# A change to a kernel

A Trainium2 kernel in raw Bass. Each change is traced through the code before it is run; then its result is given, and at the end why.

## The inputs

From the reference program:

~~~python
kernel_name = 'mk_xattn_ffn_d4_seqx_r4_5b1764'
~~~

The reference program's inputs, by name, type and shape:

~~~text
x: float32 [2, 1024, 256]
ctx_1024: float32 [2, 77, 256]
fside_Bx16xSxS2_0: float32 [2, 16, 1024, 77]
mask_SxS_bc0: bool [1024, 1024]
mask_BxS2_bf1: bool [2, 77]
mask_Bx1xSxS2_bk1: bool [2, 1, 1024, 77]
mask_Bx1xSxS2_ik1: int32 [2, 1, 1024, 77]
L0_xattn_Wq: float32 [256, 256]
L0_xattn_Wk: float32 [256, 256]
L0_xattn_Wv: float32 [256, 256]
L0_xattn_hist_W: float32 [256, 512]
L0_xattn_hist_b: float32 [512]
L0_xattn_hist_ln_g: float32 [512]
L0_xattn_hist_ln_b: float32 [512]
L0_xattn_ctx_W1: float32 [512, 128]
L0_xattn_ctx_b1: float32 [128]
L0_xattn_ctx_W2: float32 [128, 1]
L0_xattn_ctx_b2: float32 [1]
L0_xattn_kg_W1: float32 [512, 256]
L0_xattn_kg_b1: float32 [256]
L0_xattn_kg_ln_g: float32 [256]
L0_xattn_kg_ln_b: float32 [256]
L0_xattn_kg_W2: float32 [256, 144]
L0_xattn_kg_b2: float32 [144]
L0_xattn_proj_W: float32 [256, 256]
L0_xattn_proj_b: float32 [256]
L0_ffn_w_gate: float32 [768, 256]
L0_ffn_w_up: float32 [768, 256]
L0_ffn_w_down: float32 [256, 768]
L1_xattn_ln_x_g: float32 [256]
L1_xattn_ln_x_b: float32 [256]
L1_xattn_ln_l_g: float32 [256]
L1_xattn_ln_l_b: float32 [256]
L1_xattn_qn_g: float32 [64]
L1_xattn_kn_g: float32 [64]
L1_xattn_Wq: float32 [256, 1024]
L1_xattn_Wkv: float32 [256, 2048]
L1_xattn_Wout: float32 [1024, 256]
L1_xattn_bout: float32 [256]
L1_ffn_gate_w: float32 [256, 8]
L1_ffn_w1: float32 [8, 256, 1024]
L1_ffn_w2: float32 [8, 1024, 256]
L2_xattn_Wq: float32 [256, 256]
L2_xattn_bq: float32 [256]
L2_xattn_Wk: float32 [256, 256]
L2_xattn_bk: float32 [256]
L2_xattn_Wv: float32 [256, 256]
L2_xattn_bv: float32 [256]
L2_xattn_Wo: float32 [256, 256]
L2_xattn_bo: float32 [256]
L2_ffn_Wr: float32 [256, 8]
L2_ffn_br: float32 [8]
L2_ffn_W1: float32 [8, 256, 1024]
L2_ffn_b1: float32 [8, 1024]
L2_ffn_W2: float32 [8, 1024, 256]
L2_ffn_b2: float32 [8, 256]
L3_xattn_Wq: float32 [256, 256]
L3_xattn_bq: float32 [256]
L3_xattn_Wk: float32 [256, 256]
L3_xattn_bk: float32 [256]
L3_xattn_Wv: float32 [256, 256]
L3_xattn_bv: float32 [256]
L3_xattn_Wo: float32 [256, 256]
L3_xattn_bo: float32 [256]
L3_ffn_gate_w: float32 [256, 8]
L3_ffn_w1: float32 [8, 256, 1024]
L3_ffn_b1: float32 [8, 1024]
L3_ffn_w2: float32 [8, 1024, 256]
L3_ffn_b2: float32 [8, 256]
~~~

## The kernel

This version passes the check below. Parts that the changes do not touch are left out, as marked.

~~~python
from contextlib import ExitStack
import concourse.bass as bass
from concourse import mybir
ALU = mybir.AluOpType
ACT = mybir.ActivationFunctionType
F32 = mybir.dt.float32
BF16 = mybir.dt.bfloat16
U8 = mybir.dt.uint8
I32 = mybir.dt.int32
U32 = mybir.dt.uint32
AX_X = mybir.AxisListType.X
RMAX = bass.bass_isa.ReduceOp.max
P = 128
B, S, D = 2, 1024, 256
NCTX = 77
H = 16
HD = D // H
T = B * S
TILES = T // P
TPB = S // P
# ... lines 21 to 24 left out
def chain(eng, sem, base=0):
    done = [0]
    def step(ins):
        done[0] += 1
        ins.then_inc(sem, 1)
        eng.wait_ge(sem, base + done[0])
        return ins
    step.done = done
    return step
# ... lines 34 to 37 left out
    def sb(self, name, shape, dt=F32):
        return self.ctx.enter_context(self.nc.sbuf_tensor(f"{self.tag}_{name}", shape, dt))
    def ps(self, name, shape, dt=F32):
        return self.ctx.enter_context(self.nc.psum_tensor(f"{self.tag}_{name}", shape, dt))
    def sem(self, name):
        made = self.ctx.enter_context(self.nc.semaphore(f"{self.tag}_{name}"))
        self.sems.append(made)
        return made
# ... lines 46 to 61 left out
        st = Stage(nc, ctx, "set")
# ... lines 63 to 95 left out
def layernorm_stage(nc, env, tag, src, dst_tok=None, dst_T=None, ahead=None, ahead_pool=None):
    with ExitStack() as ctx:
        st = Stage(nc, ctx, tag)
        stats = st.sb("stats", [P, TILES, 6])
        mean, var, rstd = (st.sb(n, [P, TILES]) for n in ("mean", "var", "rstd"))
        RING = 4
# ... lines 102 to 106 left out
        both = dst_tok is not None and dst_T is not None
# ... lines 108 to 168 left out
        st = Stage(nc, ctx, tag)
# ... lines 170 to 212 left out
        st = Stage(nc, ctx, "fin")
# ... lines 214 to 221 left out
        sb = lambda name, shape, dt=F32: ctx.enter_context(nc.sbuf_tensor(name, shape, dt))
        self.x = sb("x_res", [P, TILES, D])
        self.ctx_tok = sb("ctx_tok", [P, B, D])
        self.ident = sb("ident", [P, P])
# ... lines 226 to 239 left out
        st = Stage(nc, ctx, tag)
        sb, ps, sem = st.sb, st.ps, st.sem
# ... lines 242 to 252 left out
        aw, one = sb("aw", [1, B, NCTX]), sb("one", [1, B])
# ... lines 254 to 406 left out
F16 = mybir.dt.float16
# ... lines 408 to 457 left out
def project_qkv(nc, env, st, ctx, w, kern_dram, q_dram, k_dram, near_dram, mixed_dram, v, spill, size, mask, other):
# ... lines 459 to 462 left out
    half = H // DC
# ... lines 464 to 466 left out
    near, diag, before = st.sb("near", [P, S]), st.sb("diag", [P, S]), st.sb("before", [P, S + 1])
# ... lines 468 to 472 left out
        st.sem(n) for n in ("loaded", "zeroed", "y_done", "y_evac", "v_done", "v_evac", "stored", "coef_loaded", "ones_set",
                            "ind_lower", "ind_made"))
    begun, mixed, mix_parts, crossed, spills, spill_done, spill_evac = (
        st.sem(n) for n in ("begun", "mixed", "mix_parts", "crossed", "spills", "spill_done", "spill_evac"))
    topped, reduced, scaled, sized, q_halved, q_split, q_stored, halved, split, before_zero = (
        st.sem(n) for n in ("topped", "reduced", "scaled", "sized", "q_halved", "q_split", "q_stored", "halved", "split",
                            "before_zero"))
    mix_stored = [st.sem(f"mix_stored{u}") for u in range(2)]
    given, after, worst = st.sb("given", [P, TPB, S], U8), st.sb("after", [P, TPB, S]), st.sb("worst", [P, 1])
    mask_loaded, after_ones, after_made, differs, found, told_sum, told = (
        st.sem(n) for n in ("mask_loaded", "after_ones", "after_made", "differs", "found", "told_sum", "told"))
# ... lines 484 to 490 left out
        for dst, src in ((wq, "Wq"), (wk, "Wk"), (wv, "Wv")):
# ... lines 492 to 591 left out
    def _(dve):
# ... lines 593 to 618 left out
        step = chain(dve, crossed)
# ... lines 620 to 631 left out
        for i, (b, c, a) in enumerate(mixes):
            row, keys = mix[:, i % 2, :], qk[:, 1, b, c]
# ... lines 634 to 656 left out
def causal_mask(nc, env, st, banks, near_dram, mixed_dram, v, spill, size, oT, sums):
    sb, sem = lambda n, *a: st.sb("tri_" + n, *a), lambda n: st.sem("tri_" + n)
    FEATS = TAP * HD
    TOP = (64, 96)
    ROWS2 = TOP[1] + 1
    BUFS = 4
    GROUP = 4
    PER_ROUND = 2 * GROUP
    ROUNDS = HEADS // PER_ROUND
    SUMS = GROUP * HD
    WIN = P + 1
    EDGES = 4
# ... lines 669 to 671 left out
    before = [sum(len(c) for c in chunks[:j]) for j in range(TPB + 1)]
    CHUNKS = before[-1]
    q11, q2 = sb("q11", [2 * FEATS, BUFS, S], F16), sb("q2", [ROWS2, BUFS, S], F16)
    k12, k1 = sb("k12", [2 * FEATS, BUFS, S], F16), sb("k1", [ROWS2, BUFS, S], F16)
    vg = sb("vg", [P, 2, GROUP, TPB, P])
    own, prev = sb("own", [P, WIN]), sb("prev", [P, WIN])
    later, ident_b, ident_h = sb("later", [P, P], BF16), sb("ident_b", [P, P], BF16), sb("ident_h", [P, P], F16)
    off = sb("off", [P, PER_ROUND, 3, TPB])
    edge, part = sb("edge", [P, EDGES, WIN], F16), sb("part", [P, 2, WIN])
    pT = sb("pT", [P, 2, 2, 512])
    ntop = sb("ntop", [P, TPB])
    top_rows = sb("top_rows", [P, TPB, ROWS2], F16)
# ... lines 684 to 688 left out
    filled, off_ready, edge_part, edge_made, scored, top_ready, split_part, split_ready = (
        sem(n) for n in ("filled", "off_ready", "edge_part", "edge_made", "scored", "top_ready", "split_part", "split_ready"))
    top_turned, top_placed, t_done, t_part, t_edged, exped, weighed, o_evac, tables = (
        sem(n) for n in ("top_turned", "top_placed", "t_done", "t_part", "t_edged", "exped", "weighed", "o_evac", "tables"))
    FILLS = 13
# ... lines 694 to 722 left out
        step = chain(pool, filled)
# ... lines 724 to 726 left out
        for row in TOP:
# ... lines 728 to 732 left out
        step(nc.gpsimd.affine_select(out=later[:], in_=later[:], compare_op=ALU.is_ge, fill=NEG, base=0, pattern=[[-1, P]],
                                     channel_multiplier=1))
# ... lines 735 to 757 left out
    def on_tensor(pe):
        def score(h, r, t):
            u, n, s = r % BUFS, order[t], TPB * h + t
            if t == 0:
                i = h // PER_ROUND if isinstance(h, int) else h_round[0]
                pe.wait_ge(staged[u], (96 * (PER_ROUND // BUFS)) * i + 96 * (r // BUFS + 1))
            if not (isinstance(s, int) and s < 2):
                pe.wait_ge(top_ready, s - 1)
            if t == 1:
                pe.wait_ge(top_placed, h)
            queries = slice(n * P, (n + 1) * P)
            first = max(n * P - 1, 0)
            for a in range(0, (n + 1) * P, 512):
                z = min(a + 512, (n + 1) * P)
                nc.tensor.matmul(s_ps(t)[:, a:z], q11[:, u, queries], k12[:, u, a:z], start=True, stop=z <= first)
            nc.tensor.matmul(s_ps(t)[:, n * P:(n + 1) * P], ident_b[:], later[:], start=False, stop=False)
            pe.wait_ge(edge_made, s + 1)
            for a in range(0, (n + 1) * P, 512):
                lo, hi = max(a, first), min(a + 512, (n + 1) * P)
                if lo < hi:
                    last = nc.tensor.matmul(s_ps(t)[:, lo:hi], ident_h[:], edge[:, t % EDGES, lo - (n * P - 1):hi - (n * P - 1)],
                                            start=False, stop=True)
            last.then_inc(scored, 1)
        def turn_top(h):
            pe.wait_ge(split_ready, h + 1)
            for n in range(TPB):
                last = nc.tensor.matmul(m_ps[0:ROWS2, n * P:(n + 1) * P], top_rows[:, n, :], ident_h[:], start=True, stop=True)
            last.then_inc(top_turned, 1)
        def by_keys(h, r, j):
            u = r % BUFS
            if j == 0:
                pe.wait_ge(top_placed, h + 1)
# ... lines 790 to 797 left out
            last.then_inc(t_done, 1)
# ... lines 799 to 811 left out
        pe.sem_inc(scored, EDGES)
        pe.wait_ge(filled, FILLS)
# ... lines 814 to 816 left out
        def body(i, last):
            for r in range(PER_ROUND):
                h = PER_ROUND * i + r
                more = not (last and r == PER_ROUND - 1)
                def ahead(t):
# ... lines 822 to 838 left out
    def on_vector(dve):
# ... lines 840 to 844 left out
        dve.wait_ge(filled, FILLS)
        def top(h, t):
            n, s = order[t], TPB * h + t
            dve.wait_ge(scored, s + 1 + EDGES)
            if t == 0:
                dve.wait_ge(split_ready, h)
            nc.vector.tensor_reduce(ntop[:, n:n + 1], s_ps(t)[:, 0:(n + 1) * P], AX_X, ALU.max, negate=True).then_inc(top_ready, 1)
        def split(h):
            hi, lo = (top_rows[:, :, row] for row in TOP)
            dve.wait_ge(top_ready, TPB * h + TPB)
            dve.wait_ge(top_turned, h)
            nc.vector.tensor_copy(hi, ntop[:]).then_inc(split_part, 1)
            dve.wait_ge(split_part, h + 1)
            nc.vector.tensor_tensor(lo, ntop[:], hi, ALU.subtract).then_inc(split_ready, 1)
        def take_off(h, r, j):
# ... lines 860 to 862 left out
            flat = t_ps.rearrange("p a n -> p (a n)")
# ... lines 864 to 866 left out
            dve.wait_ge(t_done, s + 1)
# ... lines 868 to 876 left out
        def body(i, last):
# ... lines 878 to 882 left out
            for r in range(PER_ROUND):
                h = PER_ROUND * i + r
                more = not (last and r == PER_ROUND - 1)
# ... lines 886 to 898 left out
    def on_scalar(act):
        nc.scalar.activation(ntop_dummy[:], env.eps[:], ACT.Exp).then_inc(tables, 1)
        act.wait_ge(tables, 1)
        act.wait_ge(filled, FILLS)
        act.sem_inc(exped, 1)
        def place_top(h, r):
            act.wait_ge(top_turned, h + 1)
            nc.scalar.copy(q2[TOP[0]:ROWS2, r % BUFS, :], m_ps[TOP[0]:ROWS2, :]).then_inc(top_placed, 1)
# ... lines 907 to 920 left out
        def keep(i, r, h):
            act.wait_ge(weighed, CHUNKS * h + (CHUNKS + 2))
            rows = slice(r // GROUP * SUMS, (r // GROUP + 1) * SUMS)
            for c in range(2):
                cols = slice(c * 512, (c + 1) * 512)
                for dst, src in ((oT, o_ps[0:SUMS, c, :]), (sums, o_ps[SUMS:P, c, :])):
                    nc.scalar.copy(dst[rows, bass.ds(i, 1), cols].rearrange("p z t -> p (z t)"), src).then_inc(o_evac, 1)
# ... lines 928 to 932 left out
def any_mask(nc, env, st, tag, banks, kern_dram, mask, q_dram, k_dram, v, oT, sums):
    o_dram = nc.dram_tensor(f"{tag}_o", [HEADS, HD, ROWS * WINDOWS], F32).ap()
    sb, sem = lambda n, *a: st.sb("any_" + n, *a), lambda n: st.sem("any_" + n)
    seen, gone = sb("seen", [P, WINDOWS, S], U8), sb("gone", [P, WINDOWS, S], U8)
# ... lines 937 to 949 left out
        sem(n) for n in ("mask_zero", "mask_loaded", "kern_loaded", "mask_ready", "down_made", "staged", "stored",
                         "gathered"))
    band_ready, scored, masked, summed, top_ready, exped, turned, t_evac, o_done, o_ready, padded, tables, taken, banded, band_parts, hidden, inv_ready, normed = (
        sem(n) for n in ("band_ready", "scored", "masked", "summed", "top_ready", "exped", "turned", "t_evac", "o_done",
                         "o_ready", "padded", "tables", "taken", "banded", "band_parts", "hidden", "inv_ready", "normed"))
    def on_sync(sp):
# ... lines 956 to 962 left out
        for dst, at, i, first, last in loads:
            sp.dma_start(dst[at:at + last - first, i, :], m[first:last, :]).then_inc(mask_loaded, 16)
        sp.dma_start(kern[:], kern_dram.rearrange("b (h k) -> (b h) k", h=H).partition_broadcast(P)).then_inc(kern_loaded, 16)
# ... lines 966 to 969 left out
        with sp.Fori(0, HEADS) as g:
            sp.wait_ge(scored, WINDOWS * g)
# ... lines 972 to 977 left out
        sp.dma_start(oT[:], o_dram.rearrange("(i h) d t -> (h d) i t", h=H // DC)[:, :, 0:S]).then_inc(gathered, 16)
# ... lines 979 to 989 left out
    def on_tensor(pe):
        with pe.Fori(0, HEADS) as g:
            pe.wait_ge(staged, 32 * g + 32)
            for i in range(WINDOWS):
# ... lines 994 to 998 left out
                last.then_inc(scored, 1)
# ... lines 1000 to 1015 left out
    def on_vector(dve):
# ... lines 1017 to 1021 left out
        with dve.Fori(0, HEADS) as g:
# ... lines 1023 to 1042 left out
            for i in range(WINDOWS):
                s = WINDOWS * g + i
                dve.wait_ge(scored, s + 1)
# ... lines 1046 to 1051 left out
                nc.vector.tensor_reduce(ntop[:], z[:], AX_X, ALU.max, negate=True).then_inc(top_ready, 1)
# ... lines 1053 to 1059 left out
    def on_scalar(act):
        nc.scalar.activation(total[:], env.eps[:], ACT.Exp).then_inc(tables, 1)
        act.wait_ge(tables, 1)
        with act.Fori(0, HEADS) as g:
            for i in range(WINDOWS):
                s = WINDOWS * g + i
                act.wait_ge(top_ready, s + 1)
# ... lines 1067 to 1111 left out
I = 768
IC = I // P
# ... lines 1114 to 1119 left out
CHUNKS = T // 512
# ... lines 1121 to 1123 left out
        st = Stage(nc, ctx, tag)
# ... lines 1125 to 1139 left out
def quant_weights(nc, env, st, ctx, raw, raw_loaded, wT, wdT):
# ... lines 1141 to 1145 left out
    part = lambda k: raw[:, k * IC * D:(k + 1) * IC * D]
# ... lines 1147 to 1158 left out
    flat = [wT[:, 0].rearrange("p c i -> p (c i)"), wT[:, 1].rearrange("p c i -> p (c i)"), wdT[:].rearrange("p c d -> p (c d)")]
    @block.vector
    def _(dve):
        step = chain(dve, linked)
# ... lines 1163 to 1180 left out
    def _(act):
        for n in range(len(pieces) // 4):
# ... lines 1183 to 1185 left out
            nc.scalar.copy(flat[k][:, at0:at0 + 512], t_ps[:, n % 2, :]).then_inc(evacuated, 1)
def quant_unit(nc, env, st, ctx, xnT, wT, wdT, load_next):
    sb, ps, sem = st.sb, st.ps, st.sem
# ... lines 1189 to 1193 left out
    both = sb("both", [P, 2])
    rnd = sb("rnd", [P, 1])
    h_ps = [ps("h_ps0", [P, T]), ps("h_ps1", [P, T])]
    rnd_set, linked, top_ready, reduced, scale_ready, x_ready = (
        sem(n) for n in ("rnd_set", "linked", "top_ready", "reduced", "scale_ready", "x_ready"))
    h_done, up_evac, gate_evac, topped, g_lifted, g_whole, sig_ready, sig_lifted, sig_whole, gs_ready = (
        sem(n) for n in ("h_done", "up_evac", "gate_evac", "topped", "g_lifted", "g_whole", "sig_ready", "sig_lifted", "sig_whole",
                         "gs_ready"))
    u_lifted, u_whole, gs_lifted, gs_whole, o_ready, o_lifted, o_whole, y_done, added = (
        sem(n) for n in ("u_lifted", "u_whole", "gs_lifted", "gs_whole", "o_ready", "o_lifted", "o_whole", "y_done", "added"))
# ... lines 1204 to 1212 left out
    def _(pool):
        nc.gpsimd.memset(rnd[:], ROUND).then_inc(rnd_set, 1)
        for k in range(5):
            pool.wait_ge(top_ready, k + 1)
            nc.gpsimd.partition_all_reduce(col(amax, k), col(top, k), P, RMAX).then_inc(reduced, 1)
# ... lines 1218 to 1239 left out
    def largest(buf, k, o, done):
        nc.vector.tensor_reduce(tops[:, k - 1, o:o + 1], buf[:, o, :], AX_X, ALU.max, apply_absolute_value=True).then_inc(done, 1)
# ... lines 1242 to 1258 left out
    def _(dve):
        step = chain(dve, linked)
        def send(k, done, count):
            dve.wait_ge(done, count)
            nc.vector.tensor_reduce(col(top, k), tops[:, k - 1, :], AX_X, ALU.max).then_inc(top_ready, 1)
        def scales(k):
            dve.wait_ge(reduced, k + 1)
# ... lines 1266 to 1268 left out
        nc.vector.tensor_reduce(col(top, X), xnT[:].rearrange("p c t -> p (c t)"), AX_X, ALU.max,
                                apply_absolute_value=True).then_inc(top_ready, 1)
        scales(X)
        for n in range(CHUNKS):
            part = xnT[:, :, n * 512:(n + 1) * 512]
            step(nc.vector.tensor_scalar(part, part, col(inv, X), ROUND, ALU.mult, ALU.add))
            step(nc.vector.tensor_scalar(part, part, -ROUND, -QA - 1.0, ALU.add, ALU.max))
            nc.vector.tensor_scalar(part, part, QA, col(scale, X), ALU.min, ALU.mult).then_inc(x_ready, 1)
# ... lines 1277 to 1311 left out
        for n in range(CHUNKS):
            part = gate[:, :, n * 512:(n + 1) * 512]
            dve.wait_ge(o_lifted, n + 1)
            nc.vector.tensor_scalar(part, part, -ROUND, QA, ALU.add, ALU.min).then_inc(o_whole, 1)
# ... lines 1316 to 1324 left out
    def _(act):
        act.wait_ge(rnd_set, 1)
        def lift(buf, k, done):
            nc.scalar.activation(buf, buf, ACT.Identity, bias=rnd[:, 0:1], scale=col(inv, k)).then_inc(done, 1)
# ... lines 1329 to 1349 left out
DH = 64
INNER = H * DH
PAIRS = INNER // P
KT = TPB + 1
KEYS = S + NCTX
KPAD = KT * P
# ... lines 1356 to 1358 left out
class LatentWeights:
    def __init__(self, nc, ctx, args, name):
        st = Stage(nc, ctx, "lw")
        self.wq, self.wkv = st.sb("wq", [P, DC, INNER]), st.sb("wkv", [P, DC, 2 * INNER])
        self.loaded = st.sem("loaded")
        self.sources = ((self.wkv, args[f"{name}_Wkv"]), (self.wq, args[f"{name}_Wq"]))
# ... lines 1365 to 1370 stand in the diff
        st = Stage(nc, ctx, tag)
        sb = st.sb
        p = {n: sb(n, s) for n, s in (("mean", [P, TILES + B]), ("rstd", [P, TILES + B]), ("affine", [P, 4, DC]), ("gain", [P, 1]),
                                       ("gmax", [P, 1]), ("hide_key", [P, B]), ("v_scale", [P, 1]), ("y_scale", [P, 1]))}
        p["wq"], p["wkv"] = weights.wq, weights.wkv
# ... lines 1376 to 1381 stand in the diff
                sti = Stage(nc, inner, f"{tag}b{b}")
                qT, kT = sti.sb("qT", [P, 2, PAIRS, S], F16), sti.sb("kT", [P, 2, PAIRS, KEYS], F16)
                v = sti.sb("v", [P, KT, H, 2 * DH], F16)
                with ExitStack() as deep:
                    latent_project(nc, env, Stage(nc, deep, f"{tag}p{b}"), deep, b, p, qT, kT, v)
                with ExitStack() as deep:
                    latent_attend(nc, env, Stage(nc, deep, f"{tag}a{b}"), deep, b, p, qT, kT, v)
                with ExitStack() as deep:
                    latent_emit(nc, env, Stage(nc, deep, f"{tag}o{b}"), deep, w, b, p, qT)
def latent_norms(nc, env, outer, tag, args, w, p, weights):
    with ExitStack() as ctx:
        st = Stage(nc, ctx, tag + "n")
        stats = st.sb("stats", [P, TILES + B, 6])
        var = st.sb("var", [P, TILES + B])
        mask_in = st.sb("mask_in", [P, B, NCTX], U8)
        wout = st.sb("wout", [P, PAIRS, D])
# ... lines 1398 to 1405 stand in the diff
        block = ctx.enter_context(nc.Block())
        @block.sync
        def _(sp):
            sp.dma_start(wout[:], w("Wout").rearrange("(c p) n -> p c n", p=P)).then_inc(out_loaded, 16)
            for k, n in enumerate(("ln_l_g", "ln_x_g", "ln_l_b", "ln_x_b")):
                sp.dma_start(p["affine"][:, k, :], w(n).rearrange("(c p) -> p c", p=P), allow_slow_non_contiguous=True).then_inc(loaded, 16)
            for i, n in enumerate(("qn_g", "kn_g")):
                sp.dma_start(gains[:, i, :], w(n).partition_broadcast(P)).then_inc(loaded, 16)
            for half in range(2):
                rows = slice(half * DH, (half + 1) * DH)
# ... lines 1416 to 1419 left out
            sp.dma_start(hidden_key[0:NCTX], args["mask_BxS2_bf1"].rearrange("b k -> k b"), allow_slow_non_contiguous=True).then_inc(loaded, 16)
            sp.wait_ge(loaded, 192)
            sp.wait_ge(out_loaded, 16)
            sp.wait_ge(weights, 32)
# ... lines 1424 to 1430 stand in the diff
        def _(dve):
            step = chain(dve, linked)
            step(nc.vector.memset(stats[:, TILES:, :], 0.0))
            with dve.Fori(0, TILES // UNROLL) as i:
# ... lines 1435 to 1440 left out
            for k in range(2):
                nc.vector.tensor_reduce(top[:, k:k + 1], p["affine"][:, 2 * k:2 * k + 2, :].rearrange("p a c -> p (a c)"), AX_X, ALU.max,
                                        apply_absolute_value=True).then_inc(topped, 1)
# ... lines 1444 to 1448 left out
            nc.vector.tensor_reduce(top[:, 3:4], wout[:].rearrange("p c n -> p (c n)"), AX_X, ALU.max,
                                    apply_absolute_value=True).then_inc(topped, 1)
            dve.wait_ge(counted, TILES + B + DC)
            nc.vector.tensor_tensor(top[:, 2:3], scale[:, 0:1], scale[:, 1:2], ALU.max).then_inc(topped, 1)
            merge_stats(nc, step, p["mean"][:], var[:], stats, D)
            latents, context = slice(0, TILES), slice(TILES, TILES + B)
# ... lines 1455 to 1469 left out
            dve.wait_ge(reduced, 1)
# ... lines 1471 to 1474 left out
            nc.vector.tensor_scalar(out_scale, out_scale, HALF_TOP, None, ALU.mult).then_inc(down_ready, 1)
# ... lines 1476 to 1481 left out
            dve.wait_ge(wo_halved, 1)
            nc.vector.scalar_tensor_tensor(p["wo"][:, 1], wout[:], out_scale, p["wo"][:, 0], ALU.mult, ALU.subtract).then_inc(wo_split, 1)
            dve.wait_ge(wo_split, 1)
        @block.scalar
        def _(act):
            act.wait_ge(var_ready, 2)
            nc.scalar.activation(p["rstd"][:], var[:], ACT.Sqrt).then_inc(std_ready, 1)
            act.wait_ge(down_ready, 1)
            nc.scalar.activation(p["wo"][:, 0], wout[:], ACT.Identity, scale=scale[:, 1:2]).then_inc(wo_halved, 1)
def latent_project(nc, env, st, ctx, b, p, qT, kT, v):
    sb, ps, sem = st.sb, st.ps, st.sem
# ... lines 1493 to 1501 left out
        sem(n) for n in ("normed", "x_turned", "x_evac", "q_done", "k_done", "v_done", "v_halved", "v_split"))
    squared, summed, rooted, floored, inv_ready, scaled, turned, evacuated, table_loaded, halved = (
        sem(n) for n in ("squared", "summed", "rooted", "floored", "inv_ready", "scaled", "turned", "evacuated", "table_loaded", "halved"))
    block = ctx.enter_context(nc.Block())
    g0 = b * TPB
    LAST = TPB
# ... lines 1508 to 1522 left out
    def _(dve):
        def normalise(n, u, reuse):
# ... lines 1525 to 1527 left out
            if rows == P:
                src, col = tile_of(env.x, n + g0), bass.ds(n + g0, 1)
            else:
                src, col = env.ctx_tok[0:rows, b, :], slice(TILES + b, TILES + b + 1)
# ... lines 1532 to 1540 left out
        def scale(n):
# ... lines 1542 to 1548 left out
            for k in sides:
                if not (isinstance(n, int) and n == 0):
                    dve.wait_ge(turned, 4 * n + (2 * k - 2))
                src = (q_ps, k_ps)[k]
                nc.vector.tensor_tensor(qk[0:rows, k, :].rearrange("p (h d) -> p h d", h=H),
                                        src[0:rows, :].rearrange("p (h d) -> p h d", h=H),
                                        rn[0:rows, k, :].unsqueeze(2).to_broadcast([rows, H, DH]), ALU.mult).then_inc(scaled, 1)
        def rest(n, k):
            rows = rows_of(n)
            for half in range(2):
                dve.wait_ge(halved, 2 * side_at(n, k) + (half + 1))
                src = t_ps[:, half * 512:(half + 1) * 512].rearrange("p (c t) -> p c t", c=4)[:, :, 0:rows]
                hi, lo = ((qT, kT)[k][:, i, half * 4:(half + 1) * 4, bass.ds(n * P, rows)] for i in range(2))
                if k == 0:
                    nc.vector.tensor_tensor(lo, src, hi, ALU.subtract).then_inc(evacuated, 1)
                else:
                    nc.vector.scalar_tensor_tensor(lo, src, p["gain"][:, 0:1], hi, ALU.mult, ALU.subtract).then_inc(evacuated, 1)
# ... lines 1566 to 1569 left out
        def work(n, u):
            more = not (isinstance(n, int) and n == LAST)
# ... lines 1572 to 1592 left out
    def _(act):
# ... lines 1594 to 1611 left out
        def root(n):
# ... lines 1613 to 1616 left out
            src, dst = (ss[0:rows], rn[0:rows]) if len(sides_of(n)) == 2 else (ss[0:rows, 1, :], rn[0:rows, 1, :])
            nc.scalar.activation(dst, src, ACT.Sqrt, scale=1.0 / DH).then_inc(rooted, 1)
# ... lines 1619 to 1621 left out
        def halve(n, k):
            rows = rows_of(n)
            for half in range(2):
                act.wait_ge(turned, 2 * side_at(n, k) + (half + 1))
                dst = (qT, kT)[k][:, 0, half * 4:(half + 1) * 4, bass.ds(n * P, rows)]
                nc.scalar.activation(dst, t_ps[:, half * 512:(half + 1) * 512].rearrange("p (c t) -> p c t", c=4)[:, :, 0:rows],
                                     ACT.Identity, scale=1.0 if k == 0 else p["gain"][:, 0:1]).then_inc(halved, 1)
        def work(n, u):
            more = not (isinstance(n, int) and n == LAST)
# ... lines 1631 to 1651 left out
    def _(pe):
# ... lines 1653 to 1680 left out
        def turn_side(n, k):
            rows = rows_of(n)
            pe.wait_ge(scaled, side_at(n, k) + 1)
            for half in range(2):
                if not (isinstance(n, int) and n == 0 and k == 0):
                    pe.wait_ge(evacuated, 2 * side_at(n, k) + (half - 1))
                for c in range(4 * half, 4 * half + 4):
                    last = nc.tensor.transpose(t_ps[:, c * P:c * P + rows], qk[0:rows, k, c * P:(c + 1) * P],
                                               env.ident[0:rows, 0:rows])
                last.then_inc(turned, 1)
        def work(n, u):
            more = not (isinstance(n, int) and n == LAST)
            for k in range(2):
                if more and k in sides_of(n + 1):
# ... lines 1695 to 1697 left out
                if more and k == 0:
# ... lines 1699 to 1701 left out
            if more:
# ... lines 1703 to 1705 left out
            queries_or_keys(0, 0, k, False)
        turn_x(1, 1, True)
        values(0, 0, 0, False)
        values(0, 0, 1, True)
# ... lines 1710 to 1729 stand in the diff
    by_tile = o_ps[:, :, 0:PER_BANK * VW].rearrange("p b (n d) -> p b n d", d=VW)
    scores = lambda h, n: s_ps[:, 0:KEYS] if not (isinstance(h, int) and h == 0 and n % 2) else (
        banks[:, 0:3, :].rearrange("p a n -> p (a n)")[:, 0:KEYS])
    ntop_of = lambda h: mix[:, 0:QT] if isinstance(h, int) and h == 0 else s_ps[:, 3 * 512 - QT:]
    through = lambda h, n: QT * h + n if not (isinstance(h, int) and h == 0) else max(n - 1, 0)
# ... lines 1735 to 1742 stand in the diff
    block = ctx.enter_context(nc.Block())
    def pairs(eng, body):
        body(0, True, False)
        with eng.Fori(1, HEAD_PAIRS - 1) as i:
            body(i, False, False)
        body(HEAD_PAIRS - 1, False, True)
    def out_heads(i, u, part):
        return qT[:, part, bass.ds(i, 1), :].rearrange("p a (n d) -> p (a n) d", n=QT)[:, :, u * DH:(u + 1) * DH]
# ... lines 1751 to 1754 left out
            eng.wait_ge(rounded_dve, ON_DVE * h + (j - sum(a < j for a in BY_ACT) + 1))
    @block.sync
    def _(sp):
        def stage(i, u, reuse):
# ... lines 1759 to 1769 stand in the diff
            for part in range(2):
                cols = slice(part * DH, (part + 1) * DH)
                sp.dma_start(vh[:, u, 0:TPB, part, 0:DH], v[:, 0:TPB, head, cols].rearrange("p t a d -> p t (a d)")).then_inc(v_staged[u], 16)
                sp.dma_start(vh[0:NCTX, u, TPB, part, 0:DH], v[0:NCTX, TPB, head, cols].rearrange("p a d -> p (a d)")).then_inc(v_staged[u], 16)
        for u in range(2):
            stage(0, u, False)
        with sp.Fori(1, HEAD_PAIRS) as i:
            for u in range(2):
# ... lines 1778 to 1790 stand in the diff
            wait_rounded(pool, h, j)
            pool.wait_ge(lo_used, g + 1)
            nc.gpsimd.tensor_tensor(p_lo[0:rows, slot, :], p32[0:rows, slot, :], p_hi[0:rows, slot, :], ALU.subtract).then_inc(rested, 1)
        def body(i, first, last):
            for u in range(2):
                for j in range(KT):
                    rest(2 * i + u, u, j)
        pairs(pool, body)
    @block.tensor
# ... lines 1800 to 1806 stand in the diff
            for g in range(3):
                cols = slice(g * 512, min((g + 1) * 512, KEYS))
                nc.tensor.matmul(scores(h, n)[:, cols], q11[:, u, rows], k12[:, u, cols], start=True, stop=g < 2)
            nc.tensor.matmul(scores(h, n)[:, S:KEYS], ident_b[:], p["hide"][:, b, :], start=False, stop=True).then_inc(scored, 1)
        def turn_top(h):
            pe.wait_ge(split_ready, h + 1)
            for n in range(QT):
                last = nc.tensor.matmul(s_ps[0:ROWS2, n * P:(n + 1) * P], top_rows[:, n, :], ident[:], start=True, stop=True)
            last.then_inc(top_turned, 1)
        def by_keys(h, u, j, begun):
            rows = rows_of(j)
            keys = slice(j * P, j * P + rows)
            if j == 0:
                pe.wait_ge(top_placed, h + 1)
            for c in range(2):
                if begun:
                    pe.wait_ge(exped, EXPS * h + (2 * j + c - 1))
                cols = slice(c * 512, (c + 1) * 512)
                nc.tensor.matmul(t_ps[0:rows, c, :], k12[:, u, keys], q11[:, u, cols], start=True, stop=False)
                nc.tensor.matmul(t_ps[0:rows, c, :], k1[:, u, keys], q2[:, u, cols], start=False, stop=True).then_inc(t_done, 1)
        def weigh(weights, h, u, j, parts, used):
            rows, slot = rows_of(j), slot_of(u, j)
            for n in range(QT):
                bank, at = n // PER_BANK, n % PER_BANK * VW
                for part in parts:
                    wide = VW if part == 0 else DH
                    last = nc.tensor.matmul(o_ps[:, bank, at:at + wide], weights[0:rows, slot, n * P:(n + 1) * P],
                                            vh[0:rows, u, j, part, 0:wide],
                                            start=len(parts) > 1 and part == 0 and j == 0 and n % PER_BANK == 0,
                                            stop=len(parts) == 1 and j == KT - 1 and n % PER_BANK == PER_BANK - 1)
# ... lines 1837 to 1841 left out
            wait_rounded(pe, h, j)
            weigh(p_hi, h, u, j, (0, 1), hi_used)
        def weigh_lo(h, u, j):
            pe.wait_ge(rested, KT * h + (j + 1 + RING))
# ... lines 1846 to 1865 stand in the diff
                        by_keys(h + 1, 1 - u, 0, True)
# ... lines 1867 to 1872 stand in the diff
                    for n in ahead[1:]:
# ... lines 1874 to 1886 stand in the diff
                dve.wait_ge(split_ready, h)
            nc.vector.tensor_reduce(ntop_of(h)[:, n:n + 1], scores(h, n), AX_X, ALU.max, negate=True).then_inc(top_ready, 1)
        def split(h):
            hi, lo = (top_rows[:, :, r] for r in TOP)
            dve.wait_ge(top_ready, QT * h + QT)
            dve.wait_ge(top_turned, h)
            nc.vector.tensor_copy(hi, ntop_of(h)).then_inc(split_part, 1)
            dve.wait_ge(split_part, h + 1)
            nc.vector.tensor_tensor(lo, ntop_of(h), hi, ALU.subtract).then_inc(split_ready, 1)
        def round_off(h, u, j):
            g, slot, rows = KT * h + j, slot_of(u, j), rows_of(j)
# ... lines 1898 to 1901 left out
        def level(h):
            dve.wait_ge(lo_used, KT * h + (KT + RING))
            dve.wait_ge(o_split, h)
            nc.vector.reciprocal(inv[:], by_tile[:, :, :, DH]).then_inc(inverted, 1)
            dve.wait_ge(inverted, h + 1)
            nc.vector.tensor_tensor(mix.rearrange("p (b n d) -> p b n d", b=2, d=DH), by_tile[:, :, :, 0:DH],
                                    inv[:].unsqueeze(3).to_broadcast([P, 2, PER_BANK, DH]), ALU.mult).then_inc(levelled, 1)
        def out_rest(h, i, u):
            dve.wait_ge(o_halved, h + 1)
            nc.vector.tensor_tensor(out_heads(i, u, 1), mix.rearrange("p (n d) -> p n d", d=DH), out_heads(i, u, 0),
                                    ALU.subtract).then_inc(o_split, 1)
# ... lines 1913 to 1919 stand in the diff
                more = not (last and u == 1)
# ... lines 1921 to 1933 stand in the diff
        level(H - 1)
        out_rest(H - 1, HEAD_PAIRS - 1, 1)
        dve.wait_ge(o_split, H)
    @block.scalar
# ... lines 1938 to 1944 stand in the diff
        def round_off(h, u, j):
            g, slot, rows = KT * h + j, slot_of(u, j), rows_of(j)
            act.wait_ge(exped, 2 * g + 2)
            act.wait_ge(hi_used, g + 1)
            nc.scalar.copy(p_hi[0:rows, slot, :], p32[0:rows, slot, :]).then_inc(rounded_act, 1)
        def out_halve(h, i, u):
            act.wait_ge(levelled, h + 1)
            nc.scalar.copy(out_heads(i, u, 0), mix.rearrange("p (n d) -> p n d", d=DH)).then_inc(o_halved, 1)
        place_top(0, 0)
        def body(i, first, last):
            for u in range(2):
                h = 2 * i + u
                for j in range(KT):
                    rows, slot, g = rows_of(j), slot_of(u, j), KT * h + j
                    act.wait_ge(rested, g + 1)
                    for c in range(2):
                        act.wait_ge(t_done, EXPS * h + (2 * j + c + 1))
# ... lines 1962 to 1973 stand in the diff
    oT = st.sb("oT", [P, 2, 2, PAIRS, P], F16)
    bout = st.sb("bout", [P, D])
    t_ps, y_ps = st.ps("t_ps", [P, 2, 2, PAIRS * P], F16), st.ps("y_ps", [P, 4, 512])
    loaded, turned, hi_evac, lo_evac, y_done, biased, added = (
        st.sem(n) for n in ("loaded", "turned", "hi_evac", "lo_evac", "y_done", "biased", "added"))
# ... lines 1979 to 1990 left out
    def _(pe):
        def turn(n):
# ... lines 1993 to 1995 left out
            for part in range(2):
                for i in range(PAIRS):
                    last = nc.tensor.transpose(t_ps[:, n % 2, part, i * P:(i + 1) * P], o16[:, part, i, n * P:(n + 1) * P], p["ident"][:])
# ... lines 1999 to 2043 left out
        st = Stage(nc, ctx, tag)
# ... lines 2045 to 2091 left out
        st.sem(n) for n in ("lg_done", "shifted", "exped", "hot_ready", "counted", "linked", "slot_ready"))
# ... lines 2093 to 2130 left out
        step = chain(dve, linked)
# ... lines 2132 to 2185 left out
        st.sem(n) for n in ("x_turned", "x_evac", "h_done", "h_evac", "h_turned", "hT_evac", "y_done", "y_evac"))
# ... lines 2187 to 2326 left out
def cross_attention_stage(nc, env, tag, args, name, mask, side, hides):
    w = lambda n: args[f"{name}_{n}"]
    with ExitStack() as ctx:
        st = Stage(nc, ctx, tag)
        qT, kbd = st.sb("qT", [P, DC, T]), st.sb("kbd", [P, DC, B, H // DC * NCTX])
# ... lines 2332 to 2338 left out
def cross_operands(nc, env, st, ctx, w, mask, hides, qT, kbd, v, neg):
    sb, ps, sem = st.sb, st.ps, st.sem
    half = H // DC
# ... lines 2342 to 2347 left out
    ctxT, kT = sb("ctxT", [P, DC, B * NCTX]), sb("kT", [P, DC, B * NCTX])
    q_ps, c_ps, k_ps, v_ps = ps("q_ps", [P, 4, 512]), ps("c_ps", [P, 512]), ps("k_ps", [P, 512]), ps("v_ps", [P, 512])
    kv_loaded, q_loaded, mask_loaded, ones_set, ind_lower, ind_made, bqs_ready, neg_ready = (
        sem(n) for n in ("kv_loaded", "q_loaded", "mask_loaded", "ones_set", "ind_lower", "ind_made", "bqs_ready", "neg_ready"))
    ctx_turned, ctx_evac, k_done, k_ready, kbd_ready, v_done, v_ready, q_done, q_evac = (
        sem(n) for n in ("ctx_turned", "ctx_evac", "k_done", "k_ready", "kbd_ready", "v_done", "v_ready", "q_done", "q_evac"))
# ... lines 2354 to 2435 left out
def cross_attend(nc, env, st, ctx, side, qT, kbd, v, neg, out):
    sb, ps, sem = st.sb, st.ps, st.sem
    half = H // DC
# ... lines 2439 to 2446 left out
    scored, biased, z_part, z_added, top_ready, shifted, exped = (
        sem(n) for n in ("scored", "biased", "z_part", "z_added", "top_ready", "shifted", "exped"))
    summed, inv_ready, p_turned, p_evac, weighed, normed, table_loaded = (
        sem(n) for n in ("summed", "inv_ready", "p_turned", "p_evac", "weighed", "normed", "table_loaded"))
# ... lines 2451 to 2469 left out
    def _(sp):
        def load(b, g, u):
            if not (isinstance(g, int) and g < 2):
                sp.wait_ge(scored, g - 1)
            sp.dma_start(q[:, u], qT[:, :, bass.ds(g * P, P)]).then_inc(q_placed[u], 16)
# ... lines 2475 to 2480 left out
    def _(pool):
        def hide(g, u):
            bt = by_head(bias[:, u, :])
            pool.wait_ge(side_loaded[u], of_buffer(g, u))
            nc.gpsimd.tensor_tensor(bt, bt, spread(neg[:, bass.ds(g, 1), :], [P, H, NCTX]), ALU.add).then_inc(biased, 1)
        def shift(g, u):
            zt = by_head(z[:, u, :])
            pool.wait_ge(top_ready, g + 1)
            nc.gpsimd.tensor_tensor(zt, zt, spread(top[:, u, :].unsqueeze(2), [P, H, NCTX]), ALU.subtract).then_inc(shifted, 1)
# ... lines 2490 to 2501 left out
    def _(pe):
        def score(b, g, u):
            pe.wait_ge(q_placed[u], of_buffer(g, u))
            pe.wait_ge(z_added, g + AHEAD)
            for k, heads in enumerate(BANK_HEADS):
                for c in range(DC):
                    mine = [h for h in heads if h // half == c]
                    if mine:
                        at = (mine[0] - heads[0]) * NCTX
                        last = nc.tensor.matmul(s_ps[:, k, at:at + len(mine) * NCTX], q[:, u, c, :],
                                                kbd[:, c, b, (mine[0] % half) * NCTX:(mine[-1] % half + 1) * NCTX],
                                                start=True, stop=True)
            last.then_inc(scored, 1)
# ... lines 2515 to 2535 left out
    def _(dve):
        def attend(b, g, u):
            dve.wait_ge(scored, g + 1)
# ... lines 2539 to 2541 left out
            for k, heads in enumerate(BANK_HEADS):
                n, cols = len(heads), slice(heads[0] * NCTX, (heads[-1] + 1) * NCTX)
# ... lines 2544 to 2548 left out
            nc.vector.tensor_reduce(top[:, u, :], by_head(z[:, u, :]), AX_X, ALU.max).then_inc(top_ready, 1)
        def normalise(b, g, u):
# ... lines 2551 to 2557 left out
            nc.vector.tensor_tensor(by_head(tile_of(out, g)), by_head(o_ps[:, u, 0:D]),
                                    spread(inv[:, u, :].unsqueeze(2), [P, H, HD]), ALU.mult).then_inc(normed, 1)
# ... lines 2560 to 2586 left out
        st = Stage(nc, ctx, tag)
# ... lines 2588 to 2606 left out
    above, same = st.sb("above", [P, TILES, E, E]), st.sb("same", [P, TILES, E, E])
# ... lines 2608 to 2611 left out
        st.sem(n) for n in ("loaded", "ones_set", "lower_made", "lg_done", "shifted", "exped", "linked", "gate_ready",
                            "g_turned", "gT_ready", "y_done", "added"))
# ... lines 2614 to 2655 left out
        step = chain(dve, linked)
# ... lines 2657 to 2680 left out
def gated_experts(nc, env, st, ctx, xnT, gate, load_raw, raw_loaded, raw1, raw2, b1):
    CHUNK = 512
    CHUNKS = T // CHUNK
# ... lines 2684 to 2686 left out
    RING = 4
# ... lines 2688 to 2697 left out
    x_halved, x_split, topped, reduced, sized, w_halved, w_split = (
        st.sem(n) for n in ("x_halved", "x_split", "topped", "reduced", "sized", "w_halved", "w_split"))
    h_done, h_halved, h_split, y_done, y_added, table_loaded = (
        st.sem(n) for n in ("h_done", "h_halved", "h_split", "y_done", "y_added", "table_loaded"))
# ... lines 2702 to 2712 left out
    def _(sp):
        def pair(i, last):
# ... lines 2715 to 2726 left out
    def _(pe):
# ... lines 2728 to 2749 left out
        def pair(i, last):
# ... lines 2751 to 2766 left out
    def _(act):
        nc.scalar.activation(h32[:, 0, 0:1], env.eps[:], ACT.Relu).then_inc(table_loaded, 1)
        act.wait_ge(table_loaded, 1)
        for n in range(CHUNKS):
            cols = slice(n * CHUNK, (n + 1) * CHUNK)
# ... lines 2772 to 2785 left out
        def pair(i, last):
            for k in range(STEPS):
                v, n, s = after(i, k)
                more = not last or k < CHUNKS
# ... lines 2790 to 2801 left out
    def _(dve):
# ... lines 2803 to 2839 left out
        def pair(i, last):
            for k in range(STEPS):
                v, n, s = after(i, k)
                more = not last or k < CHUNKS
# ... lines 2844 to 2857 left out
        for n in range(CHUNKS):
            cols = slice(n * CHUNK, (n + 1) * CHUNK)
# ... lines 2860 to 2872 left out
        env = Env(nc, ctx)
# ... lines 2874 to 2900 left out
~~~

## The check

Each version is built for the chip and then run in the instruction-level simulator with its race detector on. The run must end, and the outputs must be finite and agree with the reference within bounds. A version can fail by a data race, a semaphore race, a deadlock, NaN or inf, wrong values, a read of memory that it has not written, or a refusal by the build. The simulator fills memory that was never written with NaN and refuses most reads of bytes that still belong to an earlier tile.

## Change 1, to the kernel above

~~~diff
--- before.py
+++ after.py
@@ -1365,6 +1365,8 @@
     def load(self, sp):
         for buf, src in self.sources:
             sp.dma_start(buf[:], src.rearrange("(c p) n -> p c n", p=P)).then_inc(self.loaded, 16)
+TOPS = (DH, DH + 32)
+SLOTS = 2
 def latent_attention_stage(nc, env, tag, args, name, weights):
     w = lambda n: args[f"{name}_{n}"]
     with ExitStack() as ctx:
@@ -1376,6 +1378,8 @@
         p["hide"] = sb("hide", [P, B, NCTX], BF16)
         p["ident"] = sb("ident16", [P, P], F16)
         p["wo"] = sb("wo16", [P, 2, PAIRS, D], F16)
+        p["ident_b"], p["top_rows"] = sb("ident_b", [P, P], BF16), sb("top_rows", [P, TPB, TOPS[1] + 1], F16)
+        p["k1"], p["vh"] = sb("k1", [TOPS[1] + 1, SLOTS, KEYS], F16), sb("vh", [P, 2, KT, 2, DH + 2], F16)
         latent_norms(nc, env, st, tag, args, w, p, weights.loaded)
         for b in range(B):
             with ExitStack() as inner:
@@ -1398,8 +1402,8 @@
         top, amax, scale = st.sb("top", [P, 4]), st.sb("amax", [P, 4]), st.sb("scale", [P, 3])
         loaded, out_loaded, counted, linked, var_ready, std_ready = (
             st.sem(n) for n in ("loaded", "out_loaded", "counted", "linked", "var_ready", "std_ready"))
-        topped, reduced, down_ready, wo_halved, wo_split, ident_made = (
-            st.sem(n) for n in ("topped", "reduced", "down_ready", "wo_halved", "wo_split", "ident_made"))
+        topped, reduced, down_ready, wo_halved, wo_split, filled = (
+            st.sem(n) for n in ("topped", "reduced", "down_ready", "wo_halved", "wo_split", "filled"))
         gains, small = st.sb("gains", [P, 2, DH]), st.sb("small", [P, 1])
         hidden_key = st.sb("hidden_key", [P, B], U8)
         key_zero = st.sem("key_zero")
@@ -1424,7 +1428,16 @@
         @block.gpsimd
         def _(pool):
             nc.gpsimd.memset(hidden_key[:], 0.0).then_inc(key_zero, 1)
-            nc.gpsimd.tensor_copy(p["ident"][:], env.ident[:]).then_inc(ident_made, 1)
+            nc.gpsimd.tensor_copy(p["ident"][:], env.ident[:]).then_inc(filled, 1)
+            nc.gpsimd.tensor_copy(p["ident_b"][:], env.ident[:]).then_inc(filled, 1)
+            nc.gpsimd.memset(p["top_rows"][:], 0.0).then_inc(filled, 1)
+            nc.gpsimd.memset(p["vh"][:, :, :, 0, DH:DH + 1], 1.0).then_inc(filled, 1)
+            pool.wait_ge(filled, 4)
+            nc.gpsimd.memset(p["k1"][DH:], 0.0).then_inc(filled, 1)
+            for k, row in enumerate(TOPS):
+                pool.wait_ge(filled, 5 + k)
+                nc.gpsimd.memset(p["k1"][row:row + 1], 1.0).then_inc(filled, 1)
+            pool.wait_ge(filled, 7)
             pool.wait_ge(topped, 4)
             nc.gpsimd.partition_all_reduce(amax[:], top[:], P, RMAX).then_inc(reduced, 1)
         @block.vector
@@ -1710,20 +1723,18 @@
         tiles(pe, work)
 def latent_attend(nc, env, st, ctx, b, p, qT, kT, v):
     sb, ps, sem = st.sb, st.ps, st.sem
-    TOP = (DH, DH + 32)
+    TOP = TOPS
     ROWS2 = TOP[1] + 1
     QT = TPB
-    EXPS, HEAD_PAIRS, FILLS, RING = 2 * KT, H // 2, 6, 3
+    EXPS, HEAD_PAIRS, RING = 2 * KT, H // 2, 3
     VW = DH + 1
     PER_BANK = 4
     BY_ACT = (1, 3, 5, 7)
     ON_DVE = KT - len(BY_ACT)
-    q11, q2 = sb("q11", [P, 2, S], F16), sb("q2", [ROWS2, 2, S], F16)
-    k12, k1 = sb("k12", [P, 2, KEYS], F16), sb("k1", [ROWS2, 2, KEYS], F16)
-    vh = sb("vh", [P, 2, KT, 2, VW + 1], F16)
+    q11, q2 = sb("q11", [P, SLOTS, S], F16), sb("q2", [ROWS2, SLOTS, S], F16)
+    k12, k1, vh = sb("k12", [P, SLOTS, KEYS], F16), p["k1"], p["vh"]
     p32, p_hi, p_lo = sb("p32", [P, RING, S]), sb("p_hi", [P, RING, S], F16), sb("p_lo", [P, RING, S], F16)
-    ident, ident_b = p["ident"], sb("ident_b", [P, P], BF16)
-    top_rows = sb("top_rows", [P, QT, ROWS2], F16)
+    ident, ident_b, top_rows = p["ident"], p["ident_b"], p["top_rows"]
     inv = sb("inv", [P, 2, PER_BANK])
     s_ps, banks = ps("s_ps", [P, 3 * 512]), ps("banks", [P, 5, 512])
     t_ps, o_ps, mix = banks[:, 0:2, :], banks[:, 2:4, :], banks[:, 4, :]
@@ -1735,8 +1746,8 @@
     rows_of = lambda j: P if j < TPB else NCTX
     slot_of = lambda u, j: (u * KT + j) % RING
     qk_staged, v_staged = ([sem(f"{n}_staged{u}") for u in range(2)] for n in ("qk", "v"))
-    filled, scored, top_ready, split_part, split_ready, top_turned, top_placed = (
-        sem(n) for n in ("filled", "scored", "top_ready", "split_part", "split_ready", "top_turned", "top_placed"))
+    scored, top_ready, split_part, split_ready, top_turned, top_placed = (
+        sem(n) for n in ("scored", "top_ready", "split_part", "split_ready", "top_turned", "top_placed"))
     t_done, exped, rounded_dve, rounded_act, rested, hi_used, lo_used, table_loaded = (
         sem(n) for n in ("t_done", "exped", "rounded_dve", "rounded_act", "rested", "hi_used", "lo_used", "table_loaded"))
     inverted, levelled, o_halved, o_split = (sem(n) for n in ("inverted", "levelled", "o_halved", "o_split"))
@@ -1759,11 +1770,14 @@
             h = 2 * i + u
             half, pair = slice(u * DH, (u + 1) * DH), bass.ds(i, 1)
             flat = lambda ap: ap.rearrange("p a n -> p (a n)")
-            if reuse:
-                sp.wait_ge(t_done, EXPS * h - EXPS)
-            for dst, src in ((q11[0:DH, u], qT[half, 0, pair]), (q11[DH:P, u], qT[half, 0, pair]), (q2[0:DH, u], qT[half, 1, pair]),
-                             (k12[0:DH, u], kT[half, 0, pair]), (k12[DH:P, u], kT[half, 1, pair]), (k1[0:DH, u], kT[half, 0, pair])):
-                sp.dma_start(dst, flat(src)).then_inc(qk_staged[u], 16)
+            early = KT - 2
+            for cols, done in ((slice(0, early * P), 2 * early), (slice(early * P, KEYS), EXPS)):
+                if reuse:
+                    sp.wait_ge(t_done, EXPS * h - 2 * EXPS + done)
+                for dst, part in ((k12[0:DH, u, cols], 0), (k12[DH:P, u, cols], 1), (k1[0:DH, u, cols], 0)):
+                    sp.dma_start(dst, flat(kT[half, part, pair, cols])).then_inc(qk_staged[u], 16)
+            for dst, part in ((q11[0:DH, u], 0), (q11[DH:P, u], 0), (q2[0:DH, u], 1)):
+                sp.dma_start(dst, flat(qT[half, part, pair])).then_inc(qk_staged[u], 16)
             if reuse:
                 sp.wait_ge(lo_used, KT * h - KT + RING)
             head = bass.ds(h, 1)
@@ -1778,13 +1792,6 @@
                 stage(i, u, True)
     @block.gpsimd
     def _(pool):
-        step = chain(pool, filled)
-        step(nc.gpsimd.memset(k1[DH:ROWS2], 0.0))
-        for row in TOP:
-            step(nc.gpsimd.memset(k1[row:row + 1], 1.0))
-        step(nc.gpsimd.memset(vh[:, :, :, 0, DH:VW], 1.0))
-        step(nc.gpsimd.memset(top_rows[:], 0.0))
-        step(nc.gpsimd.tensor_copy(ident_b[:], env.ident[:]))
         pool.sem_inc(rested, RING)
         def rest(h, u, j):
             g, slot, rows = KT * h + j, slot_of(u, j), rows_of(j)
@@ -1800,7 +1807,7 @@
     def _(pe):
         def score(h, i, u, n):
             if n == 0:
-                pe.wait_ge(qk_staged[u], 96 * i + 96)
+                pe.wait_ge(qk_staged[u], 144 * i + 144)
                 pe.wait_ge(top_placed, h)
             pe.wait_ge(top_ready, through(h, n))
             rows = slice(n * P, (n + 1) * P)
@@ -1846,20 +1853,20 @@
             weigh(p_lo, h, u, j, (0,), lo_used)
         pe.sem_inc(hi_used, RING)
         pe.sem_inc(lo_used, RING)
-        pe.wait_ge(filled, FILLS)
         for n in range(QT):
             score(0, 0, 0, n)
         turn_top(0)
         by_keys(0, 0, 0, False)
-        beside = {0: (0,), 1: (1,), 2: (2,), 3: (3, 4), 4: (5,), 5: (6,), 6: (7,)}
+        beside = {0: (0,), 1: (1,), 2: (2,), 3: (3, 4), 4: (5,), 5: (6, 7)}
         def body(i, first, last):
             for u in range(2):
                 h = 2 * i + u
                 more = not (last and u == 1)
                 for j in range(KT):
                     ahead = beside.get(j, ()) if more else ()
-                    for n in ahead[0:1]:
-                        score(h + 1, i + u, 1 - u, n)
+                    if j:
+                        for n in ahead[0:1]:
+                            score(h + 1, i + u, 1 - u, n)
                     if j < KT - 1:
                         by_keys(h, u, j + 1, True)
                     elif more:
@@ -1867,6 +1874,8 @@
                     if j == 0:
                         if not (first and u == 0):
                             weigh_lo(h - 1, 1 - u, KT - 1)
+                        for n in ahead:
+                            score(h + 1, i + u, 1 - u, n)
                         continue
                     if j == 1:
                         weigh_hi(h, i, u, 0)
@@ -1874,13 +1883,12 @@
                         score(h + 1, i + u, 1 - u, n)
                     weigh_hi(h, i, u, j)
                     weigh_lo(h, u, j - 1)
-                    if more and j == KT - 2:
+                    if more and j == KT - 3:
                         turn_top(h + 1)
         pairs(pe, body)
         weigh_lo(H - 1, 1, KT - 1)
     @block.vector
     def _(dve):
-        dve.wait_ge(filled, FILLS)
         def top(h, n):
             dve.wait_ge(scored, QT * h + (n + 1))
             if n == 0:
@@ -1913,7 +1921,7 @@
         for n in range(QT):
             top(0, n)
         split(0)
-        beside = {0: (0,), 1: (1,), 2: (2,), 3: (3, 4), 4: (5,), 5: (6,), 6: (7,)}
+        beside = {0: (0,), 1: (1,), 2: (2,), 3: (3, 4), 4: (5,), 5: (6, 7)}
         def body(i, first, last):
             for u in range(2):
                 h = 2 * i + u
@@ -1921,13 +1929,13 @@
                 for j in range(KT):
                     if j == 1 and not (first and u == 0):
                         level(h - 1)
+                    if more and j == KT - 3:
+                        split(h + 1)
                     if j not in BY_ACT:
                         round_off(h, u, j)
                     if more:
                         for n in beside.get(j, ()):
                             top(h + 1, n)
-                        if j == KT - 2:
-                            split(h + 1)
                     if j == 5 and not (first and u == 0):
                         out_rest(h - 1, i + (u - 1), 1 - u)
         pairs(dve, body)
@@ -1938,7 +1946,6 @@
     def _(act):
         nc.scalar.activation(inv[:, 0, 0:1], env.eps[:], ACT.Exp).then_inc(table_loaded, 1)
         act.wait_ge(table_loaded, 1)
-        act.wait_ge(filled, FILLS)
         def place_top(h, u):
             act.wait_ge(top_turned, h + 1)
             nc.scalar.copy(q2[TOP[0]:ROWS2, u, :], s_ps[TOP[0]:ROWS2, 0:S]).then_inc(top_placed, 1)
@@ -1962,12 +1969,12 @@
                         bias = p["hide_key"][0:rows, b:b + 1] if j == TPB else 0.0
                         nc.scalar.activation(p32[0:rows, slot, c * 512:(c + 1) * 512], t_ps[0:rows, c, :], ACT.Exp, bias=bias,
                                              scale=p["gmax"][0:rows, 0:1]).then_inc(exped, 1)
+                    if j == KT - 2 and not (last and u == 1):
+                        place_top(h + 1, 1 - u)
                     if j in BY_ACT:
                         round_off(h, u, j)
                     if j == 2 and not (first and u == 0):
                         out_halve(h - 1, i + (u - 1), 1 - u)
-                    if j == KT - 1 and not (last and u == 1):
-                        place_top(h + 1, 1 - u)
         pairs(act, body)
         out_halve(H - 1, HEAD_PAIRS - 1, 1)
 def latent_emit(nc, env, st, ctx, w, b, p, o16):
~~~

### Trace

1. The hunks in order.
 - `TOPS = (64, 96)` and `SLOTS = 2` become module names.
 - `p` gains `ident_b`, `top_rows`, `k1` and `vh`, in the outer stage.
 - `ident_made` becomes `filled`.
 - Pool in `latent_norms` now makes the constants.
 - `latent_attend` takes `k1`, `vh`, `top_rows` and `ident_b` from `p`; `FILLS`, its `filled` semaphore and three waits on it go.
 - `stage` issues nine q/k DMAs instead of six, with two thresholds on `t_done`; `score` waits for `144 * i + 144`.
 - PE: the score at j=0 moves after `weigh_lo`, score 7 moves to j=5, and `turn_top` moves to j=6.
 - DVE: `split(h + 1)` moves to the start of j=6.
 - ACT: `place_top(h + 1)` moves to j=7, before `round_off`.

2. Names and shapes. KT=9, QT=8, KEYS=1101, EXPS=18. `TOPS[1] + 1` is 97, which equals `ROWS2`; `DH + 2` equals `VW + 1`; TPB equals QT. All four moved buffers therefore keep their shapes. A later module line rebinding `SLOTS` or `TOPS` would matter, since both are read at call time; many top-level lines are left out and no printed line rebinds them. A hidden use of `ident_made` is likewise not visible; the printed one is only an increment.

3. Space. The buffers now also live through norms, project and emit: 256 + 1552 + 4404 + 4752 = 10964 bytes per partition. The attend phase held them before, so its sum is unchanged. Emit prints only 9 KiB of its own against attend's 37 KB. Project's buffers are left out (lines 1493 to 1501), so its total cannot be formed.

4. Pool fills. Four instructions bring `filled` to 4, on disjoint buffers. After `pool.wait_ge(filled, 4)`, the memset of `k1[DH:]` covers partitions 64 to 96 and gives 5. Row 64 waits for 5 and gives 6; row 96 waits for 6 and gives 7. The Trainium skill's GPSIMD page warns that consecutive Pool instructions are no barrier between Q7 cores; the overlapping memsets are separated by waits on completion, so the ones land after the zeros. `pool.wait_ge(filled, 7)` then closes the whole set. All operands are SBUF, legal for Pool.

5. Who orders those fills with attend, now that the `filled` waits are gone? They run inside the norms `nc.Block()`, Pool itself does not get past `pool.wait_ge(filled, 7)` until they land, and `latent_project`, a further block, stands between. `qT` and `kT` cross from project's block to attend's DMAs with no printed shared semaphore, so the block end carries these orders. DVE is also ordered by `dve.wait_ge(reduced, 1)`, which follows the Pool wait.

6. Do the constants survive to b=1? In attend, DMAs write `k1[0:DH]` and `vh[..., 0:DH]`; DVE writes columns 64 and 96 of `top_rows`. Rows 64 to 96 of `k1`, the ones column at index 64 of `vh`, and the zero columns are never overwritten. Part 1 of `vh` is read with width `DH`, and tile 8 with 77 rows, so no unwritten byte is read.

7. Staging. `early` = 7, so columns 0:896 wait for 18(h-2)+14 and columns 896:1101 for 18(h-2)+18. Slot u last held head h-2. Count 18(h-2)+14 is met by the second matmul of j=6, c=1, and the Trainium skill states that matmuls complete in program order. The readers left on that slot are `by_keys` at j=7 and 8, which read columns 896 on. Could a score still read the early columns of that slot? `score(h-2)` was issued before `by_keys(h-2, 0)`, and `score(h-1)` uses the other slot. So the early writes are ordered. `q11` and `q2` are written only after the second threshold, the old 18h-18. For h=2: 14, then 18. For h=15: 248, then 252.

8. Does the new source form build? `kT[half, part, pair, cols]` has a middle size of 1 and a partial last range, flattened by "p a n -> p (a n)". The printed `keep` does the same on `dst[rows, bass.ds(i, 1), cols]`, which builds. The last dim is contiguous: 896 or 205 elements.

9. Counts. Nine DMAs of 16 give 144 per stage. Head h+1 is scored with pair index i+u, and (h+1)//2 = i+u, so the threshold fits. Can a next stage's increment meet an earlier wait? Its first DMA needs `t_done` from matmuls issued after that wait, so no.

10. PE order for a middle head h:
 - j=0: by_keys 1, lo(h-1,8), score 0.
 - j=1: score 1, by_keys 2, hi 0, hi 1, lo 0.
 - j=2: score 2, by_keys 3, hi 2, lo 1.
 - j=3: score 3, by_keys 4, score 4, hi 3, lo 2.
 - j=4: score 5, by_keys 5, hi 4, lo 3.
 - j=5: score 6, by_keys 6, score 7, hi 5, lo 4.
 - j=6: by_keys 7, hi 6, lo 5, turn_top.
 - j=7: by_keys 8, hi 7, lo 6.
 - j=8: by_keys(h+1,0), hi 8, lo 7.

 Each n from 0 to 7 appears once: `if j:` guards the early call, and j=0 leaves by `continue`.

11. Is there a cycle through j=0 and 1? lo(h-1,8) needs Pool's rest, which needs DVE's round_off(h-1,8), the last item of DVE's previous head. DVE then does round_off(h,0), fed by by_keys(h,0) from the previous trip, and top(h+1,0), which waits for score 0. Score 0 needs `top_placed` h+1, given by ACT at j=7 of head h-1, and staging of h+1, which needs only the by_keys of h-1. `level(h-1)` waits for lo(h-1,8), already issued. Score 1 needs top 0, which precedes `level` on DVE. No cycle.

12. The tail. DVE does tops 6 and 7 at j=5; `out_rest(h-1)` needs ACT's `out_halve` at j=2, which needs only `level`. `split(h+1)` needs eight tops and `top_turned` h+1, both earlier. round_off 6 follows; PE's hi 6 waits on it, then turn_top finds the split done. ACT at j=7 has exp 7 from by_keys 7, then place_top waits for turn_top, issued after lo 5. lo 5 needs ACT's round_off 5, earlier. hi 7 waits for ACT's round_off 7, after place_top. by_keys(h+1,0) needs place_top and exp 8, c=0, which needs rest(h,5). All come earlier.

13. PSUM. Place_top reads banks 0 and 1 of `s_ps` on partitions 64 to 96; the next writer, score(h+2,0), waits for `top_placed`. `ntop` sits in columns 1528 to 1535 of bank 2, past the scores, and turn_top writes columns 0:1024 after `split_ready`. During the split PE writes only `banks`. Each score waits for the previous reduce through `top_ready`. No two engines meet in a bank.

14. `q2` rows 64 to 96 of slot 1-u: their last reader is by_keys(h-1,8), issued before turn_top(h+1), whose semaphore ACT waits on. DMAs into that slot write rows 0 to 63 only.

15. First and last trips. For h=0, score(1,0) follows by_keys(0,1), with `place_top(0, 0)` before ACT's loop and `split(0)` before DVE's. For h=15, `more` is false on PE and DVE and ACT's guard is `not (last and u == 1)`; all three skip together.

16. Weighing: no fault found. The riskiest new access is the early overwrite of `k12` and `k1`; `sp.wait_ge(t_done, EXPS * h - 2 * EXPS + done)` closes it. The remaining doubts are project's unseen space and the unseen top-level names. The forecast is a pass.

Verdict before the run: it passes the check (chance of passing: 85 in 100).

### Result

The version passed the check. It also gave the right result on a Trainium2 chip.

## Why change 1 passed

A near version failed with a data race:

~~~text
RaceCondition: Serialization hazard (Pool instruction with Q7 core 4 writing SBUF partitions 64-79 then Pool instruction with Q7 core 0 writing SBUF partitions 64-79): the earlier instruction is Pool instruction #847 and engine Pool is only synchronized with Pool instructions through #842 when the current instruction issues; two Q7 cores both reading, or both writing, the same 16 SBUF partitions at the same time can corrupt data and hang the Pool engine (seen on trn2 hardware). Make the Pool engine wait for the earlier instruction's completion before it issues the current one.
Earlier instruction:
[cut]
~~~

From that version to this one:

~~~diff
--- before.py
+++ after.py
@@ -1433,4 +1433,5 @@
             nc.gpsimd.memset(p["top_rows"][:], 0.0).then_inc(filled, 1)
             nc.gpsimd.memset(p["vh"][:, :, :, 0, DH:DH + 1], 1.0).then_inc(filled, 1)
+            pool.wait_ge(filled, 4)
             nc.gpsimd.memset(p["k1"][DH:], 0.0).then_inc(filled, 1)
             for k, row in enumerate(TOPS):
~~~

The likeliest break is on Pool in `latent_norms`. `memset(p["k1"][DH:], 0.0)` starts at partition 64, so its core 0 serves partitions 64-79. The four fills counted on `filled` before it start at partition 0, where core 4 serves 64-79. The buffers differ, but two Q7 cores would be writing one 16-partition group. The Trainium skill's GPSIMD page says a Pool instruction does not hold back the next one between cores. The deciding rule, no two cores both reading, or both writing, the same 16 partitions at once, comes from the message.

`pool.wait_ge(filled, 4)` keeps it right: the four fills are complete before the `k1` memset issues. Later waits for 5 and 6 cover the rows, among them row 96, whose core 0 serves the group that core 2 of the wide memset wrote.

The near version differs by that wait alone. Its message names core 4, then core 0, both writing 64-79, with the earlier instruction #847 and Pool synchronized only through #842. The current instruction can only be the `k1[DH:]` memset, since the row memsets wait for 5 and 6; which start-0 fill is #847 is cut off. In the kernel before the change, `step` waited after each fill, and that `k1` memset came first.

The chip run of this version gave the right result; the near version on a chip is not run.

The trace in hindsight. The forecast was right. Step 4 decided it: it quoted `pool.wait_ge(filled, 4)` and the missing barrier between cores. It gave the waits the job of separating "overlapping memsets" and never saw that disjoint buffers clash through their start partitions, 0 against 64.

Step 11, "needs only the by_keys of h-1", is false: `stage` also waits on `lo_used`, and SP first passes the previous head's wait, for lo(h-2,8), issued earlier.

Step 13, "Each score waits for the previous reduce", is false for head 0: `max(n - 1, 0)` covers reduces up to n-2, and alternating banks protect it. Its placing of `ntop` in bank 2 of `s_ps` is false for head 0 too, where `ntop_of` gives columns of `mix`.

Steps 2 and 3 left names and project's space open on left-out lines; the passing build and run settle both.

To carry over. When Pool fills are moved or their per-instruction waits thinned, compare the start partitions of successive Pool instructions, even on different buffers: a changed start can put another Q7 core on the same 16 partitions, and where both instructions read or both write them, the later one needs a completion wait or an explicit drain before it.
